# A change to a kernel

A Trainium2 kernel in raw Bass. Each change is traced through the code before it is run; then its result is given, and at the end why.

## The inputs

From the reference program:

~~~python
kernel_name = 'mk_flamingo_gated_d1_seqx_r8_ed53b6'
~~~

The reference program's inputs, by name, type and shape:

~~~text
x: float32 [32, 64, 256]
ctx_2048: float32 [32, 64, 256]
mask_BxS2_bk0: bool [32, 64]
g_xattn: float32 [1]
g_ffn: float32 [1]
L0_ffn_gate_w: float32 [16, 256]
L0_ffn_w1: float32 [16, 352, 256]
L0_ffn_w2: float32 [16, 256, 176]
L0_ffn_shared_w1: float32 [704, 256]
L0_ffn_shared_w2: float32 [256, 352]
~~~

## The kernel

This version passes the check below. Parts that the changes do not touch are left out, as marked.

~~~python
from contextlib import ExitStack
import concourse.bass as bass
from concourse import mybir
B, S, M, D = 32, 64, 64, 256
P = 128
N = B * S
T = N // P
BT = P // S
KC = D // P
G = 4
NGRP = T // G
GT = G * P
E, I, TOPK = 16, 176, 6
IC = 2
IR = I // IC
SI = 352
SC = -(-SI // P)
W1C = KC * 2 * I
ROW = D + E
U = 8
R = 4
ST = (TOPK * N + E * (P - 1)) // P
SW = -(-ST // U) * U
EPS = 1e-5
MASKED = -1e30 * D ** 0.5
AHEAD = 3
C_IDENT, C_IOTA, C_TRI, C_K128, C_ID1, C_PAD, C_END = 0, 128, 256, 384, 400, 416, 417
RAW2 = 3
LATE2 = 6
BY_POOL2 = (0, 1, 2, 3)
HOT = 4
def srows(c):
    return min(P, SI - c * P)
def sparse_block(nc, x, ctx_n, ctx_t, mask, gates, gate_w, w1, w1s, w2, w2s, consts, sel, out):
    f32, f32r, f16 = mybir.dt.float32, mybir.dt.float32r, mybir.dt.float16
    u8, i32, u32 = mybir.dt.uint8, mybir.dt.int32, mybir.dt.uint32
    ALU, ACT, AX = mybir.AluOpType, mybir.ActivationFunctionType, mybir.AxisListType
    rows_dram = nc.dram_tensor("rows_dram", (N + P, ROW), f32, kind="Internal").ap()
    sums = [nc.dram_tensor(f"sum_{k}", (N + P, D), f32, kind="Internal").ap() for k in "xy"]
    with ExitStack() as stack:
        def sem(name):
            return stack.enter_context(nc.semaphore(name))
        def allocator(s):
            return lambda name, shape, dt=f32: s.enter_context(nc.sbuf_tensor(name, shape, dt))
        sb = allocator(stack)
# ... lines 46 to 50 left out
        y = sb("y", [P, G, D])
        chosen = sb("chosen", [P, T, E], f16)
        slot_ids = sb("slot_ids", [P, SW], u32)
        tile_expert = sb("tile_expert", [1, SW], i32)
        gather_ids, scatter_ids = sb("gather_ids", [P, R], u32), sb("scatter_ids", [P, R], u32)
        iotas, tri = sb("iotas", [P, P, TOPK], f16), sb("tri", [P, P], f16)
        ones, zeros16 = sb("ones", [P, P], f16), sb("zeros16", [P, (T + 1) * E], f16)
        tiles_of, expert_of = sb("tiles_of", [P, E]), sb("expert_of", [P, 2])
        prefix = sb("prefix", [P, 2, 8 + E])
        wide = sb("wide", [P, 2, T * E])
        base = sb("base", [P, 2, E])
        places = sb("places", [P, T, 8])
        place_bits = sb("place_bits", [P, 3, T * 8], i32)
        tile_no, slot_no = sb("tile_no", [P, T, 8], f16), sb("slot_no", [P, T, 8], f16)
        first = ExitStack()
        sb = allocator(first)
        RAWC = max(W1C, SC * D)
        raw = sb("raw", [P, 4, RAWC])
        ctx_in, ctxT_in = sb("ctx_in", [P, G, D]), sb("ctxT_in", [P, G, KC, P])
        xn, xnT = sb("xn", [P, G, D]), sb("xnT", [P, G, KC, P])
        probs, probsT = sb("probs", [P, G, P]), sb("probsT", [P, G, P])
        W1sh, W1sl = sb("W1sh", [P, KC, 2 * SI], f32r), sb("W1sl", [P, KC, 2 * SI], f32r)
        W2sh, W2sl = sb("W2sh", [P, SC, D], f32r), sb("W2sl", [P, SC, D], f32r)
        gate_parts_r = sb("gate_parts_r", [P, KC, 2, E], f32r)
        Gh, Gl = gate_parts_r[:, :, 0, :], gate_parts_r[:, :, 1, :]
        raw_gate = sb("raw_gate", [P, KC, E])
        mask_words = sb("mask_words", [BT, T, P // 4], i32)
        mask_in = mask_words[:, :, :].bitcast(u8)
        any_valid, selector = sb("any_valid", [BT, T]), sb("selector", [BT, P])
        bias, selector_r = sb("bias", [BT, T, P], f32r), sb("selector_r", [BT, P], f32r)
        valid_gate = sb("valid_gate", [P, T])
        x_in = sb("x_in", [P, 2, G, D])
        stats, moments = sb("stats", [P, 2, G, 6]), sb("moments", [P, 2, G, 2])
        newton, eps, shift = sb("newton", [P, 2, 8, G]), sb("eps", [P, G]), sb("shift", [P, G])
        small = sb("small", [P, 8, G])
        router = sb("router", [P, 3, G, E])
        rsmall = sb("rsmall", [P, 4, G])
        top8 = sb("top8", [P, G, 8])
        act_s = sb("act_s", [P, 2, GT])
        hsh, hsl = sb("hsh", [P, SC, GT], f32r), sb("hsl", [P, SC, GT], f32r)
        zero = sb("zero", [P, ROW])
        first.close()
        HOT_BYTES = 2 * HOT * TOPK * (P + 2 * SW)
        hot = ExitStack()
        sb = allocator(hot)
        hot_slot = sb("hot_slot", [P, HOT, P, TOPK], f16)
        hot_tile01 = sb("hot_tile01", [P, HOT, SW, TOPK], f16)
        hot_tile = sb("hot_tile", [P, HOT, SW, TOPK], f16)
        hot.close()
        later = ExitStack()
        sb = allocator(later)
        gated, hidden = sb("gated", [P, 2, I]), sb("hidden", [P, 2, I])
        hTh, hTl = sb("hTh", [IR, 2, IC, P], f32r), sb("hTl", [IR, 2, IC, P], f32r)
        sb("hot_rest", [P, HOT_BYTES // 4 - 4 * I - 4 * IC * P])
        raw2 = sb("raw2", [IR, RAW2, 2, IC * D])
        W2h, W2l = sb("W2h", [IR, E, IC, D], f32r), sb("W2l", [IR, E, IC, D], f32r)
        later.close()
        last = ExitStack()
        sb = allocator(last)
        part = sb("part", [P, NGRP, 2, G, D])
        last.close()
        bank = stack.enter_context(nc.psum_tensor("bank", [P, 8, 512], f32))
        xnT_ps = bank[:, 0:2, :].rearrange("p b (t c n) -> p (b t) c n", t=2, c=KC)
        read_ps = bank[:, 0:2, :].rearrange("p b (t n) -> p (b t) n", t=2)
        score_ps = bank[:, 2, :].rearrange("p (t n) -> p t n", t=G)
        x2T_ps = [bank[:, b, :].rearrange("p (t c n) -> p t c n", t=2, c=KC) for b in (0, 1)]
        logit_ps, last_logit_ps = (bank[:, b, 0:G * 2 * E].rearrange("p (t q e) -> p t q e", t=G, q=2) for b in (3, 2))
        outs_ps = [bank[:, b, :].rearrange("p (t n) -> p t n", t=2) for b in (3, 6)]
        gate_ps, up_ps = [bank[:, 4, :], bank[:, 6, :]], [bank[:, 5, :], bank[:, 7, :]]
        valid_ps = bank[:, 7, 0:T]
        rank_ps = bank[:, 0, 0:(T + 1) * E].rearrange("p (t e) -> p t e", e=E)
        inverse_ps = bank[:, 1, 0:SW]
        expert_ps = bank[0:1, 2, 0:P]
        gT_ps, gu_ps, hT_ps, y_ps = bank[:, 0:2, :], bank[:, 2:4, :], bank[:, 4:6, :], bank[:, 6:8, :]
        consts_in, x_arrived, ctx_arrived = sem("consts_in"), sem("x_arrived"), sem("ctx_arrived")
        raw_in = [sem(f"raw_in_{k}") for k in range(4)]
        raw2_in = [sem(f"raw2_in_{k}") for k in range(RAW2)]
        x2_stored, rows_stored, weights_stored, pads_stored = (
            sem("x2_stored"), sem("rows_stored"), sem("weights_stored"), sem("pads_stored"))
        shared_stored = [sem("shared_stored_0"), sem("shared_stored_1")]
        gates_made, valid_reduced, valid_spread, valid_made, bias_made, routing_consts, zero_made, gate_parts = (
            sem("gates_made"), sem("valid_reduced"), sem("valid_spread"), sem("valid_made"), sem("bias_made"),
            sem("routing_consts"), sem("zero_made"), sem("gate_parts"))
# ... lines 134 to 137 left out
        high2_made, low2_made = sem("high2_made"), [sem("low2_by_vector"), sem("low2_by_pool")]
# ... lines 139 to 146 left out
        logits_done, logits_shifted, route_exp, weights_made = (
            sem("logits_done"), sem("logits_shifted"), sem("route_exp"), sem("weights_made"))
# ... lines 149 to 152 left out
        ranked, places_made = sem("ranked"), sem("places_made")
# ... lines 154 to 169 left out
        def wait(eng, s, value):
            if not (isinstance(value, int) and value <= 0):
                eng.wait_ge(s, value)
        def groups(eng, body):
            body(0)
            with eng.Fori(1, NGRP - 2) as n:
                body(n)
            body(NGRP - 2, front=False)
# ... lines 178 to 184 left out
                experts = turn(i)
                for k in range(U):
                    step(i * U + k, k, i, experts)
            experts = turn(last)
            for k in range(ST - last * U + AHEAD):
                step(last * U + k, k, last, experts)
        turns_made = [0]
        def turn_experts(eng, i, before):
            turns_made[0] += 1
            regs = [eng.alloc_register(f"expert_{turns_made[0]}_{q}") for q in range(before + U)]
            eng.load(regs, tile_expert[0:1, bass.ds(i * U - before, len(regs))])
            return {q - before: bass.RuntimeValue.of_register_unchecked(reg, min_val=0, max_val=E - 1)
                    for q, reg in enumerate(regs)}
        def high2(act, q):
            act.wait_ge(raw2_in[q % RAW2], 16 * (q // RAW2 + 1))
            nc.scalar.copy(W2h[:, 2 * q:2 * q + 2, :, :].rearrange("p e c n -> p (e c n)"),
                           raw2[:, q % RAW2, :, :].rearrange("p e n -> p (e n)")).then_inc(high2_made, 1)
        def low2(eng, engine, q):
            eng.wait_ge(high2_made, q + 1)
            at = slice(2 * q, 2 * q + 2)
            engine.tensor_tensor(W2l[:, at, :, :].rearrange("p e c n -> p (e c n)"),
                                 raw2[:, q % RAW2, :, :].rearrange("p e n -> p (e n)"),
                                 W2h[:, at, :, :].bitcast(f32).rearrange("p e c n -> p (e c n)"),
                                 ALU.subtract).then_inc(low2_made[q in BY_POOL2], 1)
        def shared_low(eng, engine, g, c):
            eng.wait_ge(s_high_made, 3 * g + c + 1)
            r = srows(c)
            engine.tensor_tensor(hsl[0:r, c, :], act_s[0:r, c % 2, :], hsh[0:r, c, :].bitcast(f32), ALU.subtract
                                 ).then_inc(s_low_made if c < 2 else s_last_low_made, 1)
        @block.sync
        def _(sp):
            def load_x(g):
                wait(sp, moments_made[0], g)
                wait(sp, x2_stored, (g - 1) * 16)
                wait(sp, x2n_made, g - 1)
                sp.dma_start(x_in[:, g % 2, :, :],
                             x[bass.ds(g * GT, GT), :].rearrange("(t p) d -> p t d", p=P)).then_inc(x_arrived, 16)
            def load_ctx(g):
                wait(sp, readout_done, g)
                sp.dma_start(ctxT_in[:, :, :, :], ctx_t[:, bass.ds(g * G, G), :, :]).then_inc(ctx_arrived, 16)
                sp.dma_start(ctx_in[:, :, :], ctx_n[bass.ds(g * GT, GT), :].rearrange("(t p) d -> p t d", p=P)
                             ).then_inc(ctx_arrived, 16)
            def load_piece(k, src, cols, made):
                wait(sp, low_made, made)
                sp.dma_start(raw[:, k, 0:cols], src).then_inc(raw_in[k], 16)
            def store_x2(g):
                sp.wait_ge(moments_made[1], g + 1)
                sp.dma_start(sums[0][bass.ds(g * GT, GT), :].rearrange("(t p) d -> p t d", p=P),
                             x_in[:, g % 2, :, :]).then_inc(x2_stored, 16)
            def store_x2n(g):
                sp.wait_ge(x2n_made, g + 1)
                sp.dma_start(rows_dram[bass.ds(g * GT, GT), 0:D].rearrange("(t p) d -> p t d", p=P),
                             rows[:, :, 0:D]).then_inc(rows_stored, 16)
            def store_weights(g):
                sp.wait_ge(weights_made, g + 1)
                sp.dma_start(rows_dram[bass.ds(g * GT, GT), D:ROW].rearrange("(t p) d -> p t d", p=P),
                             rows[:, :, D:ROW]).then_inc(weights_stored, 16)
            def store_shared(g, h):
                sp.wait_ge(s_out_made, 2 * g + h + 1)
                sp.dma_start(sums[1][bass.ds(g * GT + h * 2 * P, 2 * P), :].rearrange("(t p) d -> p t d", p=P),
                             y[:, 2 * h:2 * h + 2, :]).then_inc(shared_stored[h], 16)
            def second_weights(pieces):
                sp.wait_ge(moments_made[1], NGRP)
                for q in pieces:
                    if q >= RAW2:
                        before = q - RAW2
                        pool = before in BY_POOL2
                        sp.wait_ge(low2_made[pool], sum((p in BY_POOL2) == pool for p in range(before + 1)))
                    sp.dma_start(raw2[:, q % RAW2, :, :], w2[:, 2 * q:2 * q + 2, :]).then_inc(raw2_in[q % RAW2], 16)
            load_x(0)
            for dst, src in ((const[:, :], consts), (mask_words[:, :, :], mask), (selector[:, :], sel),
# ... lines 256 to 268 left out
            load_ctx(1)
            store_x2(0)
            store_x2n(0)
            load_x(2)
            load_piece(2, w1[3, :, :], W1C, 3)
            def body(n):
                for k in range(4):
                    sp.wait_ge(low_made, n * 4 + 4 + k)
                    sp.dma_start(raw[:, (3 + k) % 4, 0:W1C], w1[n * 4 + 4 + k, :, :]).then_inc(raw_in[(3 + k) % 4], 16)
                    if k == 1 and n + 2 < NGRP:
                        load_ctx(n + 2)
                store_x2(n + 1)
                store_x2n(n + 1)
                if n + 3 < NGRP:
                    load_x(n + 3)
                store_weights(n)
                store_shared(n, 0)
                store_shared(n, 1)
            for n in range(NGRP - 1):
                body(n)
            second_weights(range(RAW2))
            store_weights(NGRP - 1)
            store_shared(3, 0)
            store_shared(3, 1)
            second_weights(range(RAW2, E // 2))
            for k in range(R):
                sp.wait_ge(scattered[k], 16 * len(range(k, ST, R)))
            for g in range(NGRP):
                for a in range(2):
                    sp.dma_start(part[:, g, a, :, :],
                                 sums[a][g * GT:(g + 1) * GT, :].rearrange("(t p) d -> p t d", p=P)
                                 ).then_inc(parts_in[g], 16)
            for g in range(NGRP):
                sp.wait_ge(summed, g + 1)
                sp.dma_start(out[g * GT:(g + 1) * GT, :].rearrange("(t p) d -> p t d", p=P),
                             part[:, g, 0, :, :]).then_inc(out_stored, 16)
            sp.wait_ge(out_stored, 16 * NGRP)
        @block.tensor
        def _(pe):
            def split_product(dst, lh, ll, rh, rl, start, stop):
                nc.tensor.matmul(dst, lh, rh, start=start, stop=False)
                nc.tensor.matmul(dst, lh, rl, start=False, stop=False)
                return nc.tensor.matmul(dst, ll, rh, start=False, stop=stop)
            def transpose_xn(g):
                pe.wait_ge(xn_made, g + 1)
                wait(pe, moments_made[1], g)
                for t in range(G):
                    for c in range(KC):
                        end = nc.tensor.transpose(xnT_ps[:, t, c, :], xn[:, t, c * P:(c + 1) * P], identity)
                end.then_inc(xnT_done, 1)
# ... lines 319 to 329 left out
            def transpose_probs(g):
                pe.wait_ge(exp_made, g + 1)
                for t in range(G):
                    end = nc.tensor.transpose(score_ps[:, t, :], probs[:, t, :], identity)
                end.then_inc(probsT_done, 1)
            def readout(g):
                pe.wait_ge(probsT_made, g + 1)
                for t in range(G):
                    end = nc.tensor.matmul(read_ps[:, t, :], probsT[:, t, :], ctx_in[:, t, :], start=True, stop=True)
                end.then_inc(readout_done, 1)
            def transpose_x2n(g, h):
                pe.wait_ge(xnT_made, min(g + 2, NGRP) if isinstance(g, int) else g + 2)
                pe.wait_ge(x2n_made, g + 1)
                for t in range(2):
                    for c in range(KC):
                        end = nc.tensor.transpose(x2T_ps[h][:, t, c, :], rows[:, 2 * h + t, c * P:(c + 1) * P], identity)
                end.then_inc(x2T_done, 1)
            def logits(g, into=logit_ps):
                pe.wait_ge(xTl_made, 2 * g + 2)
                if into is logit_ps:
                    wait(pe, s_out_made, 2 * g - 1)
                for t in range(G):
                    for n, (a, c) in enumerate((a, c) for a in (xTh, xTl) for c in range(KC)):
                        end = nc.tensor.matmul(into[:, t, :, :], a[:, c * GT + t * P:c * GT + (t + 1) * P],
                                               gate_parts_r[:, c, :, :], start=n == 0, stop=n == 2 * KC - 1)
                end.then_inc(logits_done, 1)
            def shared_up(g, c, parts=(0, 1)):
                pe.wait_ge(xTl_made, 2 * g + 2)
                if c == 1:
                    wait(pe, s_out_made, 2 * g)
                wait(pe, s_act_made, 3 * g + c - 1)
                r = srows(c)
                for dst, at in [((gate_ps[c % 2], 0), (up_ps[c % 2], SI))[q] for q in parts]:
                    for k in range(KC):
                        a = slice(at + c * P, at + c * P + r)
                        tok = slice(k * GT, (k + 1) * GT)
                        end = split_product(dst[0:r, :], W1sh[:, k, a], W1sl[:, k, a], xTh[:, tok], xTl[:, tok],
                                            k == 0, k == KC - 1)
                if 1 in parts:
                    end.then_inc(s_up_done, 1)
            def shared_down(g, h):
                pe.wait_ge(s_low_made, 2 * g + 2)
                pe.wait_ge(s_last_low_made, g + 1)
                if h == 0:
                    pe.wait_ge(route_exp, g + 1)
                else:
                    pe.wait_ge(s_act_made, 3 * g + 2)
                for t in range(2):
                    for c in range(SC):
                        r, tok = srows(c), slice((2 * h + t) * P, (2 * h + t + 1) * P)
                        end = split_product(outs_ps[h][:, t, :], hsh[0:r, c, tok], hsl[0:r, c, tok],
                                            W2sh[0:r, c, :], W2sl[0:r, c, :], c == 0, c == SC - 1)
                end.then_inc(s_down_done, 1)
            pe.wait_ge(consts_in, 16 * 5)
            transpose_xn(0)
            pe.wait_ge(bias_made, 1)
            pe.wait_ge(gate_parts, 2)
            scores(0)
            pe.wait_ge(valid_reduced, 1)
            nc.tensor.matmul(valid_ps, selector[:, :], any_valid[:, :], start=True, stop=True).then_inc(valid_spread, 1)
            transpose_probs(0)
            readout(0)
            transpose_xn(1)
            pe.wait_ge(valid_made, 1)
            def body(n, front=True):
                logits(n)
                shared_up(n, 0, (0,))
                transpose_probs(n + 1)
                shared_up(n, 0, (1,))
                readout(n + 1)
                shared_up(n, 1)
                shared_up(n, 2)
                if front:
                    transpose_xn(n + 2)
                transpose_x2n(n + 1, 0)
                transpose_x2n(n + 1, 1)
                if front:
                    scores(n + 2)
                if not front:
                    logits(NGRP - 1, last_logit_ps)
                shared_down(n, 0)
                shared_down(n, 1)
            transpose_x2n(0, 0)
            transpose_x2n(0, 1)
            pe.wait_ge(bias_made, 2)
            scores(1)
            pe.wait_ge(low_made, 3)
            groups(pe, body)
            n = NGRP - 1
            pe.wait_ge(routing_consts, 1)
            pe.wait_ge(weights_made, NGRP)
            nc.tensor.matmul(bank[:, 0, 0:(T + 1) * E], ones[:, :], zeros16[:, :], start=True, stop=False)
            nc.tensor.matmul(bank[:, 0, 0:T * E], tri[:, :], chosen[:, :, :].rearrange("p t e -> p (t e)"),
                             start=False, stop=False)
            for t in range(T):
                later_tiles = chosen[:, t:t + 1, :].to_broadcast([P, T - t, E])
                end = nc.tensor.matmul(rank_ps[:, t + 1:T + 1, :], ones[:, :], later_tiles,
                                       start=False, stop=t == T - 1)
            end.then_inc(ranked, 1)
            def use_hot(t):
                if t % 2:
                    pe.wait_ge(hot_made, t + 1)
                else:
                    pe.wait_ge(hot_scaled, t // 2 + 1)
                for r in range(TOPK):
                    end = nc.tensor.matmul(inverse_ps, hot_slot[:, t % HOT, :, r], hot_tile[:, t % HOT, :, r],
                                           start=t == 0 and r == 0, stop=t == T - 1 and r == TOPK - 1)
                end.then_inc(hot_used, 1)
            shared_up(n, 0)
            shared_up(n, 1)
            use_hot(0)
            use_hot(1)
            shared_up(n, 2)
            for t in range(2, 6):
# ... lines 444 to 446 left out
            pe.wait_ge(expert_counted, 1)
            nc.tensor.matmul(expert_ps, expert_of[:, 1:2], identity, start=True, stop=True).then_inc(expert_turned, 1)
            for t in range(6, T):
                use_hot(t)
            def step(j, k, i, experts):
                static = isinstance(j, int)
                def transpose_rows(j1, k1, i1):
                    pe.wait_ge(gathered[k1], i1 * 16 + 16)
                    wait(pe, c_xTl_made, j1 - 1)
                    for c in range(KC):
                        end = nc.tensor.transpose(gT_ps[:, k1 % 2, c * P:(c + 1) * P],
                                                  rows[:, k1 % R, c * P:(c + 1) * P], identity)
                    end.then_inc(c_xT_done, 1)
                if static and j == 0:
                    transpose_rows(0, 0, 0)
                if not static or j + 1 < ST:
                    transpose_rows(j + 1, (k + 1) % R, i * (U // R) + (k + 1) // R)
                if not static or j < ST:
                    e = experts[k]
                    pe.wait_ge(c_xTl_made, j + 1)
                    wait(pe, c_hidden_made, j - 1)
                    for c in range(KC):
                        at = slice((k % 2) * 2 * P + c * P, (k % 2) * 2 * P + (c + 1) * P)
                        end = split_product(gu_ps[:, k % 2, 0:2 * I], xTh[:, at], xTl[:, at],
                                            W1h[:, bass.ds(e, 1), c, :].rearrange("p e n -> p (e n)"),
                                            W1l[:, bass.ds(e, 1), c, :].rearrange("p e n -> p (e n)"),
                                            c == 0, c == KC - 1)
                    end.then_inc(c_up_done, 1)
                if static and j == 1:
                    pe.wait_ge(low2_made[False], E // 2 - len(BY_POOL2))
                    pe.wait_ge(low2_made[True], len(BY_POOL2))
                if (not static) or 1 <= j <= ST:
                    k1 = (k - 1) % R
                    pe.wait_ge(c_hidden_made, j)
                    wait(pe, c_hTl_made, j - 2)
                    for c in range(IC):
                        end = nc.tensor.transpose(hT_ps[0:IR, k1 % 2, c * P:(c + 1) * P],
                                                  hidden[:, k1 % 2, c * IR:(c + 1) * IR], identity)
                    end.then_inc(c_hT_done, 1)
                if (not static) or 2 <= j <= ST + 1:
                    k2 = (k - 2) % R
                    e = experts[k - 2]
                    pe.wait_ge(c_hTl_made, j - 1)
                    wait(pe, c_y_made, j - 3)
                    for c in range(IC):
                        end = split_product(y_ps[:, k2 % 2, 0:D], hTh[:, k2 % 2, c, :], hTl[:, k2 % 2, c, :],
                                            W2h[:, bass.ds(e, 1), c, :].rearrange("p e n -> p (e n)"),
                                            W2l[:, bass.ds(e, 1), c, :].rearrange("p e n -> p (e n)"),
                                            c == 0, c == IC - 1)
                    end.then_inc(c_down_done, 1)
            pe.wait_ge(expert_made, 1)
            pe.wait_ge(ids_made, 1)
            pe.wait_ge(s_out_made, 2 * NGRP)
            slot_tiles(pe, step, lambda i: turn_experts(pe, i, 0 if isinstance(i, int) and i == 0 else R))
        @block.scalar
        def _(act):
            def copy_xnT(g):
                act.wait_ge(xnT_done, g + 1)
                nc.scalar.copy(xnT[:, :, :, :].rearrange("p t c n -> p (t c n)"),
                               bank[:, 0:2, :].rearrange("p b n -> p (b n)")).then_inc(xnT_made, 1)
            def norm_x(g):
                act.wait_ge(shift_made, g)
                for t in range(G):
                    end = nc.scalar.activation(xn[:, t, :], x_in[:, bass.ds(g % 2, 1), t, :].rearrange("p g d -> p (g d)"),
                                               ACT.Identity, bias=shift[:, t:t + 1], scale=newton[:, 0, 7, t:t + 1])
                end.then_inc(xn_made, 1)
            def exp_scores(g):
                act.wait_ge(max_made, g + 1)
                for t in range(G):
                    end = nc.scalar.activation(probs[:, t, :], score_ps[:, t, :], ACT.Exp, bias=small[:, 1, t:t + 1],
                                               scale=D ** -0.5, accum_out=small[:, 2, t:t + 1])
                end.then_inc(exp_made, 1)
            def copy_probsT(g):
                act.wait_ge(probsT_done, g + 1)
                nc.scalar.copy(probsT[:, :, :].rearrange("p t n -> p (t n)"), bank[:, 2, :]).then_inc(probsT_made, 1)
            def high_x2n(g, h):
                act.wait_ge(x2T_done, 2 * g + h + 1)
                nc.scalar.copy(xTh[:, :].rearrange("p (c t n) -> p t c n", c=KC, t=G)[:, 2 * h:2 * h + 2, :, :],
                               x2T_ps[h]).then_inc(xTh_made, 1)
            def exp_logits(g):
                act.wait_ge(logits_shifted, g + 1)
                nc.scalar.activation(router[:, 0, :, :], router[:, 1, :, :], ACT.Exp).then_inc(route_exp, 1)
            def shared_tanh(g, c):
                act.wait_ge(s_up_done, 3 * g + c + 1)
                if c == 0:
                    wait(act, s_last_low_made, g)
                else:
                    wait(act, s_low_made, 2 * g + c - 1)
                r = srows(c)
                nc.scalar.activation(act_s[0:r, c % 2, :], gate_ps[c % 2][0:r, :], ACT.Tanh, scale=0.5
                                     ).then_inc(s_tanh_made, 1)
            def shared_high(g, c):
                act.wait_ge(s_act_made, 3 * g + c + 1)
                if c == 0:
                    wait(act, s_down_done, 2 * g)
                r = srows(c)
                nc.scalar.copy(hsh[0:r, c, :], act_s[0:r, c % 2, :]).then_inc(s_high_made, 1)
            def shared_out(g, h):
                act.wait_ge(s_down_done, 2 * g + h + 1)
                wait(act, shared_stored[h], g * 16)
                nc.scalar.copy(y[:, 2 * h:2 * h + 2, :], outs_ps[h]).then_inc(s_out_made, 1)
            def high(k, dst, cols, value):
                act.wait_ge(raw_in[k], value)
                nc.scalar.copy(dst, raw[:, k, 0:cols]).then_inc(high_made, 1)
            def high_expert(e, k, value):
                high(k, W1h[:, bass.ds(e, 1), :, :].rearrange("p e c n -> p (e c n)"), W1C, value)
            act.wait_ge(consts_in, 16 * 5)
            nc.scalar.activation(gate_tanh[:, :], gates_in[:, :], ACT.Tanh).then_inc(gates_made, 1)
            nc.scalar.copy(Gh, raw_gate[:, :, :])
            nc.scalar.copy(selector_r[:, :], selector[:, :]).then_inc(gate_parts, 1)
            copy_xnT(0)
            high(0, W1sh[:, 0, :], 2 * SI, 16)
# ... lines 559 to 565 left out
            def body(n, front=True):
                def expert(k):
                    high_expert(n * 4 + 4 + k, (3 + k) % 4, n * 16 + (32 if k == 0 else 48))
                exp_logits(n)
                copy_probsT(n + 1)
                shared_tanh(n, 0)
                shared_high(n, 0)
                expert(0)
                if front:
                    norm_x(n + 2)
                shared_tanh(n, 1)
                expert(1)
                shared_tanh(n, 2)
                if front:
                    copy_xnT(n + 2)
                high_x2n(n + 1, 0)
                high_x2n(n + 1, 1)
                shared_high(n, 1)
                shared_high(n, 2)
                expert(2)
                if front:
                    exp_scores(n + 2)
                expert(3)
                shared_out(n, 0)
                shared_out(n, 1)
            high_x2n(0, 0)
            high_x2n(0, 1)
            exp_scores(1)
            for k in range(1, 4):
                high_expert(k, (3 + k) % 4, 32)
            groups(act, body)
            n = NGRP - 1
            def scale_hot(t):
                act.wait_ge(hot_made, t + 1)
                if t >= HOT:
                    act.wait_ge(hot_used, t - HOT + 1)
                nc.scalar.activation(hot_tile[:, t % HOT, :, :], hot_tile01[:, t % HOT, :, :], ACT.Copy,
                                     scale=const[:, C_ID1 + t:C_ID1 + t + 1]).then_inc(hot_scaled, 1)
            exp_logits(n)
            shared_tanh(n, 0)
            shared_high(n, 0)
            scale_hot(0)
            shared_tanh(n, 1)
            shared_high(n, 1)
            scale_hot(2)
            scale_hot(4)
            shared_tanh(n, 2)
            shared_high(n, 2)
            scale_hot(6)
            shared_out(n, 0)
            shared_out(n, 1)
            act.wait_ge(expert_turned, 1)
            nc.scalar.copy(tile_expert[:, :], expert_ps[:, 0:SW]).then_inc(expert_made, 1)
            for t in range(8, T, 2):
                scale_hot(t)
                high2(act, t // 2 - 4)
            for q in range(T // 2 - 4, LATE2):
                high2(act, q)
            def step(j, k, i, experts):
                static = isinstance(j, int)
                def high_rows(j1, k1):
                    act.wait_ge(c_xT_done, j1 + 1)
                    nc.scalar.copy(xTh[:, (k1 % 2) * 2 * P:(k1 % 2 + 1) * 2 * P], gT_ps[:, k1 % 2, 0:2 * P]
                                   ).then_inc(c_xTh_made, 1)
                if static and j == 0:
                    high_rows(0, 0)
                if not static or j + 1 < ST:
                    high_rows(j + 1, k + 1)
                if static and j == 0:
                    for q in range(LATE2, E // 2):
                        high2(act, q)
                if not static or j < ST:
                    act.wait_ge(c_up_done, j + 1)
                    nc.scalar.activation(gated[:, k % 2, :], gu_ps[:, k % 2, 0:I], ACT.Tanh, scale=0.5
                                         ).then_inc(c_tanh_made, 1)
                if (not static) or 1 <= j <= ST:
                    act.wait_ge(c_hT_done, j)
                    nc.scalar.copy(hTh[:, (k - 1) % 2, :, :], hT_ps[0:IR, (k - 1) % 2, 0:IC * P].rearrange(
                        "p (c n) -> p c n", c=IC)).then_inc(c_hTh_made, 1)
                if (not static) or 2 <= j <= ST + 1:
                    k2 = (k - 2) % R
                    act.wait_ge(c_down_done, j - 1)
                    wait(act, scattered[k2], (i * (U // R) + (k - 2) // R) * 16)
                    nc.scalar.copy(y[:, k2, :], y_ps[:, k2 % 2, 0:D]).then_inc(c_y_made, 1)
            act.wait_ge(shared_stored[0], 16 * NGRP)
            act.wait_ge(shared_stored[1], 16 * NGRP)
            slot_tiles(act, step)
        @block.vector
        def _(dve):
            def chained(ins, value):
                ins.then_inc(vector_step, 1)
                dve.wait_ge(vector_step, value)
            def chain_over():
                dve.sem_clear(vector_step)
            def x_tile(g, t):
                return x_in[:, bass.ds(g % 2, 1), t, :].rearrange("p g d -> p (g d)")
# ... lines 662 to 687 left out
            def norm(g, k, dst):
                dve.wait_ge(rstd_made[k], g + 1)
                for t in range(G):
                    end = nc.vector.tensor_scalar(dst[:, t, 0:D],
                                                  x_tile(g, t),
                                                  moments[:, k, t, 0:1], newton[:, k, 7, t:t + 1],
                                                  ALU.subtract, ALU.mult)
                return end
            def norm_x(g):
                norm(g, 0, xn).then_inc(xn_made, 1)
            def score_max(g):
                dve.wait_ge(scored, g + 1)
                chained(nc.vector.tensor_reduce(out=small[:, 0, :], in_=score_ps, axis=AX.X, op=ALU.max), 1)
                nc.vector.tensor_scalar(small[:, 1, :], small[:, 0, :], -(D ** -0.5), None, ALU.mult
                                        ).then_inc(max_made, 1)
                chain_over()
# ... lines 704 to 715 left out
            def norm_x2(g):
                wait(dve, rows_stored, g * 16)
                norm(g, 1, rows).then_inc(x2n_made, 1)
            def low_x2n(g, h):
                dve.wait_ge(xTh_made, 2 * g + h + 1)
                view = [a.rearrange("p (c t n) -> p t c n", c=KC, t=G)[:, 2 * h:2 * h + 2, :, :]
                        for a in (xTl[:, :], xTh[:, :].bitcast(f32))]
                for t in range(2):
                    end = nc.vector.tensor_tensor(view[0][:, t, :, :], x2T_ps[h][:, t, :, :], view[1][:, t, :, :],
                                                  ALU.subtract)
                end.then_inc(xTl_made, 1)
            def route(g, logit_ps=logit_ps):
# ... lines 728 to 750 left out
                nc.vector.scalar_tensor_tensor(out=rows[:, :, D:ROW], in0=router[:, 1, :, :], scalar=half_tanh[:, :],
                                               in1=now, op0=ALU.mult, op1=ALU.mult).then_inc(weights_made, 1)
                chain_over()
            def shared_act(g, c):
# ... lines 755 to 775 left out
            def ids(ring, j1, k1, made):
                nc.vector.tensor_copy(ring[:, k1:k1 + 1], slot_ids[:, bass.ds(j1, 1)]).then_inc(made, 1)
            dve.wait_ge(x_arrived, 16)
            moments_of(0, 0)
            rstd_here(0, 0)
            norm_x(0)
            def make_bias(tiles):
                nc.vector.tensor_scalar(bias[:, tiles, :], mask_in[:, tiles, :], 1.0, -MASKED, ALU.subtract, ALU.mult
                                        ).then_inc(bias_made, 1)
            dve.wait_ge(consts_in, 16 * 5)
            make_bias(slice(0, G))
            nc.vector.tensor_reduce(out=any_valid[:, :], in_=mask_in, axis=AX.X, op=ALU.max).then_inc(valid_reduced, 1)
            dve.wait_ge(gate_parts, 1)
            nc.vector.tensor_tensor(Gl, raw_gate[:, :, :], Gh.bitcast(f32), ALU.subtract
# ... lines 790 to 804 left out
            nc.vector.memset(prefix[:, :, :], 0.0)
            nc.vector.memset(zeros16[:, :], 0.0).then_inc(routing_consts, 1)
            attend(0)
            moments_of(1, 0)
            rstd_here(0, 1)
            norm_x2(0)
            def body(n, front=True):
                if front:
                    dve.wait_ge(x_arrived, n * 16 + 48)
                    dve.sem_inc(x_seen, 1)
                    moments_of(0, n + 2)
                route(n)
                shared_act(n, 0)
                attend(n + 1)
                moments_of(1, n + 1)
                rstd_here(n + 1, 1)
                norm_x2(n + 1)
                shared_act(n, 1)
                shared_act(n, 2)
                low_x2n(n + 1, 0)
                low_x2n(n + 1, 1)
                shared_low(dve, nc.vector, n, 2)
                if front:
                    score_max(n + 2)
# ... lines 829 to 833 left out
            route(n, last_logit_ps)
            dve.wait_ge(ranked, 1)
            over = wide[:, 0, :].rearrange("p (e k) -> p e k", e=E)
            chained(nc.vector.tensor_tensor(over, rank_ps[:, T, :].unsqueeze(2).to_broadcast([P, E, T]),
# ... lines 838 to 893 left out
            def step(j, k, i, experts):
                static = isinstance(j, int)
                def low_rows(j1, k1):
                    dve.wait_ge(c_xTh_made, j1 + 1)
                    at = slice((k1 % 2) * 2 * P, (k1 % 2 + 1) * 2 * P)
                    nc.vector.tensor_tensor(xTl[:, at], gT_ps[:, k1 % 2, 0:2 * P], xTh[:, at].bitcast(f32),
                                            ALU.subtract).then_inc(c_xTl_made, 1)
                if static and j == 0:
                    low_rows(0, 0)
                if not static or j + 1 < ST:
                    low_rows(j + 1, k + 1)
                if static and j == 0:
                    for q in range(LATE2, E // 2):
                        low2(dve, nc.vector, q)
                if not static or j < ST:
                    dve.wait_ge(c_tanh_made, j + 1)
                    e = experts[k]
                    g = gated[:, k % 2, :]
                    nc.vector.scalar_tensor_tensor(out=g, in0=g, scalar=1.0, in1=gu_ps[:, k % 2, 0:I],
                                                   op0=ALU.add, op1=ALU.mult).then_inc(c_gated_made, 1)
                    dve.wait_ge(c_gated_made, j + 1)
                    nc.vector.scalar_tensor_tensor(out=hidden[:, k % 2, :], in0=g, scalar=rows[:, k % R, bass.ds(e + D, 1)],
                                                   in1=gu_ps[:, k % 2, I:2 * I], op0=ALU.mult, op1=ALU.mult
                                                   ).then_inc(c_hidden_made, 1)
                if not static or j + R < ST:
                    ids(gather_ids, j + R, k % R, gather_ids_made)
                if (not static) or 2 <= j <= ST + 1:
                    wait(dve, scattered[(k - 2) % R], (i * (U // R) + (k - 2) // R) * 16)
                if (not static) or 1 <= j <= ST:
                    k1 = (k - 1) % 2
                    dve.wait_ge(c_hTh_made, j)
                    nc.vector.tensor_tensor(hTl[:, k1, :, :], hT_ps[0:IR, k1, 0:IC * P].rearrange("p (c n) -> p c n", c=IC),
                                            hTh[:, k1, :, :].bitcast(f32), ALU.subtract).then_inc(c_hTl_made, 1)
                if (not static) or 2 <= j <= ST + 1:
                    k2 = (k - 2) % R
                    ids(scatter_ids, j - 2, k2, scatter_ids_made)
# ... lines 930 to 935 left out
        def _(pool):
            def rstd(g):
                n = newton[:, 0, :, :]
                step = [0]
                def chained(ins):
                    step[0] += 1
                    ins.then_inc(pool_step, 1)
                    pool.wait_ge(pool_step, step[0])
                pool.wait_ge(moments_made[0], g + 1)
                chained(nc.gpsimd.tensor_tensor(n[:, 0, :], moments[:, 0, :, 1], eps[:, :], ALU.add))
                nc.gpsimd.tensor_scalar(n[:, 1, :], n[:, 0, :], -0.5, None, ALU.mult)
# ... lines 947 to 954 left out
                chained(nc.gpsimd.tensor_tensor(n[:, 3, :], n[:, 7, :], moments[:, 0, :, 0], ALU.mult))
                nc.gpsimd.tensor_scalar(shift[:, :], n[:, 3, :], -1.0, None, ALU.mult).then_inc(shift_made, 1)
                pool.sem_clear(pool_step)
            def low(dst, k, high, cols, value):
                pool.wait_ge(high_made, value)
                nc.gpsimd.tensor_tensor(dst, raw[:, k, 0:cols], high, ALU.subtract).then_inc(low_made, 1)
            def low_expert(e, k, value):
                low(W1l[:, bass.ds(e, 1), :, :].rearrange("p e c n -> p (e c n)"), k,
                    W1h[:, bass.ds(e, 1), :, :].bitcast(f32).rearrange("p e c n -> p (e c n)"), W1C, value)
            nc.gpsimd.memset(eps[:, :], EPS).then_inc(pool_step, 1)
            pool.wait_ge(pool_step, 1)
            pool.sem_clear(pool_step)
            rstd(1)
            for k in range(2):
                low(W1sl[:, k, :], k, W1sh[:, k, :].bitcast(f32), 2 * SI, k + 1)
            low(W2sl[:, :, :].rearrange("p c n -> p (c n)"), 2, W2sh[:, :, :].bitcast(f32).rearrange("p c n -> p (c n)"),
                SC * D, 3)
            for k in range(4):
                low_expert(k, (3 + k) % 4, 4 + k)
            def body(n, front=True):
                def expert(k):
                    low_expert(n * 4 + 4 + k, (3 + k) % 4, n * 4 + 8 + k)
                if front:
                    rstd(n + 2)
                shared_low(pool, nc.gpsimd, n, 0)
                expert(0)
                expert(1)
                shared_low(pool, nc.gpsimd, n, 1)
                expert(2)
                expert(3)
            groups(pool, body)
            for c in range(2):
                shared_low(pool, nc.gpsimd, NGRP - 1, c)
            for q in BY_POOL2:
                low2(pool, nc.gpsimd, q)
            def no_wait_in_dma():
                pool.sem_inc(dma_allowed, 1)
            def gather(j, k):
                pool.wait_ge(gather_ids_made, j + 1)
                no_wait_in_dma()
                nc.gpsimd.indirect_dma_start(
                    out=rows[:, k, :], out_offset=None, in_=rows_dram,
                    in_offset=bass.IndirectOffsetOnAxis(ap=gather_ids[:, k:k + 1], axis=0),
                    bounds_check=N + P - 1).then_inc(gathered[k], 16)
            def step(j, k, i, experts):
                static = isinstance(j, int)
                if static and j == 0:
                    for q in range(AHEAD):
                        gather(q, q)
                if not static or j + AHEAD < ST:
                    wait(pool, c_hidden_made, j)
                    gather(j + AHEAD, (k + AHEAD) % R)
                if not static or j >= 3:
                    k3 = (k - 3) % R
                    wait(pool, scattered[(k - 5) % R], (i * (U // R) + (k - 5) // R + 1) * 16)
                    pool.wait_ge(scatter_ids_made, j - 2)
                    pool.wait_ge(c_y_made, j - 2)
                    no_wait_in_dma()
                    nc.gpsimd.indirect_dma_start(
                        out=sums[k3 % 2], out_offset=bass.IndirectOffsetOnAxis(ap=scatter_ids[:, k3:k3 + 1], axis=0),
                        in_=y[:, k3, :], in_offset=None, bounds_check=N + P - 1,
                        compute_op=ALU.add).then_inc(scattered[k3], 16)
            pool.wait_ge(ids_made, 1)
            pool.wait_ge(pads_stored, 16 * 3)
            pool.wait_ge(rows_stored, 16 * NGRP)
            pool.wait_ge(weights_stored, 16 * NGRP)
            pool.wait_ge(x2_stored, 16 * NGRP)
            for h in range(2):
                pool.wait_ge(shared_stored[h], 16 * NGRP)
            slot_tiles(pool, step)
def kernel(x, ctx_2048, mask_BxS2_bk0, g_xattn, g_ffn, L0_ffn_gate_w, L0_ffn_w1, L0_ffn_w2,
# ... lines 1026 to 1056 left out
    args = {k: nc.dram_tensor("in_" + k, a.shape, mybir.dt.from_np(a.dtype), kind="ExternalInput").ap()
            for k, a in arrays.items()}
    out = nc.dram_tensor("out", (N, D), mybir.dt.float32, kind="ExternalOutput").ap()
# ... lines 1060 to 1063 left out
~~~

## The check

Each version is built for the chip and then run in the instruction-level simulator with its race detector on. The run must end, and the outputs must be finite and agree with the reference within bounds. A version can fail by a data race, a semaphore race, a deadlock, NaN or inf, wrong values, a read of memory that it has not written, or a refusal by the build. The simulator fills memory that was never written with NaN and refuses most reads of bytes that still belong to an earlier tile. The race detector takes semaphore waits and drains, with what follows from them, as order. Queue order serves between TensorE's matmuls and transposes, except in the row-tile case below; on another engine it does not order a compute instruction's write after an earlier compute instruction's read, whatever the distance. It also counts as data races, when nothing orders them, two engines on one PSUM bank and 32-partition quadrant, reads included; two matmuls from different row tiles of one tiling mode into one bank and quadrant; and two Pool instructions in which different Q7 cores both read or both write the same 16 partitions, the cores being counted from each operand's start partition. A wait on an engine's compute instruction covers its earlier compute instructions. Most reads of SBUF or PSUM bytes last written under another tensor's name are refused, padding included.

## Change 1, to the kernel above

~~~diff
--- before.py
+++ after.py
@@ -26,8 +26,8 @@
 AHEAD = 3
 C_IDENT, C_IOTA, C_TRI, C_K128, C_ID1, C_PAD, C_END = 0, 128, 256, 384, 400, 416, 417
 RAW2 = 3
-LATE2 = 6
-BY_POOL2 = (0, 1, 2, 3)
+LATE2 = 7
+BY_POOL2 = (0, 1, 2, 3, 4)
 HOT = 4
 def srows(c):
     return min(P, SI - c * P)
@@ -281,12 +281,13 @@
                 store_x2n(n + 1)
                 if n + 3 < NGRP:
                     load_x(n + 3)
+                if n + 2 == NGRP:
+                    second_weights(range(RAW2))
                 store_weights(n)
                 store_shared(n, 0)
                 store_shared(n, 1)
             for n in range(NGRP - 1):
                 body(n)
-            second_weights(range(RAW2))
             store_weights(NGRP - 1)
             store_shared(3, 0)
             store_shared(3, 1)
@@ -391,6 +392,17 @@
             readout(0)
             transpose_xn(1)
             pe.wait_ge(valid_made, 1)
+            def rank():
+                pe.wait_ge(routing_consts, 1)
+                pe.wait_ge(weights_made, NGRP)
+                nc.tensor.matmul(bank[:, 0, 0:(T + 1) * E], ones[:, :], zeros16[:, :], start=True, stop=False)
+                nc.tensor.matmul(bank[:, 0, 0:T * E], tri[:, :], chosen[:, :, :].rearrange("p t e -> p (t e)"),
+                                 start=False, stop=False)
+                for t in range(T):
+                    later_tiles = chosen[:, t:t + 1, :].to_broadcast([P, T - t, E])
+                    end = nc.tensor.matmul(rank_ps[:, t + 1:T + 1, :], ones[:, :], later_tiles,
+                                           start=False, stop=t == T - 1)
+                end.then_inc(ranked, 1)
             def body(n, front=True):
                 logits(n)
                 shared_up(n, 0, (0,))
@@ -408,6 +420,8 @@
                 if not front:
                     logits(NGRP - 1, last_logit_ps)
                 shared_down(n, 0)
+                if not front:
+                    rank()
                 shared_down(n, 1)
             transpose_x2n(0, 0)
             transpose_x2n(0, 1)
@@ -416,16 +430,6 @@
             pe.wait_ge(low_made, 3)
             groups(pe, body)
             n = NGRP - 1
-            pe.wait_ge(routing_consts, 1)
-            pe.wait_ge(weights_made, NGRP)
-            nc.tensor.matmul(bank[:, 0, 0:(T + 1) * E], ones[:, :], zeros16[:, :], start=True, stop=False)
-            nc.tensor.matmul(bank[:, 0, 0:T * E], tri[:, :], chosen[:, :, :].rearrange("p t e -> p (t e)"),
-                             start=False, stop=False)
-            for t in range(T):
-                later_tiles = chosen[:, t:t + 1, :].to_broadcast([P, T - t, E])
-                end = nc.tensor.matmul(rank_ps[:, t + 1:T + 1, :], ones[:, :], later_tiles,
-                                       start=False, stop=t == T - 1)
-            end.then_inc(ranked, 1)
             def use_hot(t):
                 if t % 2:
                     pe.wait_ge(hot_made, t + 1)
@@ -586,8 +590,14 @@
                 if front:
                     exp_scores(n + 2)
                 expert(3)
+                if not front:
+                    exp_logits(NGRP - 1)
+                    high2(act, 0)
+                    high2(act, 1)
                 shared_out(n, 0)
                 shared_out(n, 1)
+                if not front:
+                    high2(act, 2)
             high_x2n(0, 0)
             high_x2n(0, 1)
             exp_scores(1)
@@ -601,9 +611,9 @@
                     act.wait_ge(hot_used, t - HOT + 1)
                 nc.scalar.activation(hot_tile[:, t % HOT, :, :], hot_tile01[:, t % HOT, :, :], ACT.Copy,
                                      scale=const[:, C_ID1 + t:C_ID1 + t + 1]).then_inc(hot_scaled, 1)
-            exp_logits(n)
             shared_tanh(n, 0)
             shared_high(n, 0)
+            high2(act, 3)
             scale_hot(0)
             shared_tanh(n, 1)
             shared_high(n, 1)
@@ -618,8 +628,9 @@
             nc.scalar.copy(tile_expert[:, :], expert_ps[:, 0:SW]).then_inc(expert_made, 1)
             for t in range(8, T, 2):
                 scale_hot(t)
-                high2(act, t // 2 - 4)
-            for q in range(T // 2 - 4, LATE2):
+                if t in (8, 12):
+                    high2(act, t // 4 + 2)
+            for q in range(6, LATE2):
                 high2(act, q)
             def step(j, k, i, experts):
                 static = isinstance(j, int)
@@ -983,10 +994,10 @@
                 expert(2)
                 expert(3)
             groups(pool, body)
-            for c in range(2):
-                shared_low(pool, nc.gpsimd, NGRP - 1, c)
             for q in BY_POOL2:
                 low2(pool, nc.gpsimd, q)
+                if q >= len(BY_POOL2) - 3 and q < len(BY_POOL2) - 1:
+                    shared_low(pool, nc.gpsimd, NGRP - 1, q - len(BY_POOL2) + 3)
             def no_wait_in_dma():
                 pool.sem_inc(dma_allowed, 1)
             def gather(j, k):
~~~

### Trace

1. Hunks in order.
 - Constants: `LATE2` 6→7, `BY_POOL2` gains 4.
 - SP: `second_weights(range(RAW2))` moves into `body(2)`, before `store_weights(2)`; touches `raw2` slots 0 to 2 and `raw2_in`.
 - PE: the ranking matmuls become `rank()`, called between `shared_down(2, 0)` and `shared_down(2, 1)`; bank 0, `ranked`. The old block goes.
 - ACT: `exp_logits(3)`, `high2` 0 and 1 come before `shared_out(2, 0)`, and `high2` 2 after `shared_out(2, 1)`; W2h, `high2_made`.
 - ACT tail: `exp_logits(n)` removed, `high2(act, 3)` after `shared_high(3, 0)`; then q = 4, 5 at t = 8, 12, and q = 6.
 - Pool: `low2` q = 0..4, with `shared_low` 0 and 1 after q = 2 and 3.

2. Constants. ACT makes q = 0,1 | 2 | 3 | 4,5 | 6, and q = 7 in `step`: all eight, in order, so `high2_made` stays q + 1. Pool takes 0..4. DVE's low2 calls before its step loop are in omitted lines; the printed one covers `range(LATE2, 8)`, that is q = 7. PE waits for 3 from Vector and 5 from Pool, which fits 5, 6, 7.

3. `rank()` on bank 0. It overwrites `x2T_ps[0]`, last read by `high_x2n(3, 0)` and `low_x2n(3, 0)`. `logits(NGRP - 1, last_logit_ps)` before it has `pe.wait_ge(xTl_made, 2 * g + 2)`, value 8, so both readers are done. `shared_down` writes banks 3 and 6, so no open accumulation group in bank 0 is disturbed. Both waits travelled with the block. This place holds.

4. Does the moved `exp_logits(3)` close a cycle with `rank()`? It waits for `logits_shifted` 4 from DVE's `route(3)` (partly left out), fed by `logits(3)`, which PE issues before `shared_down(2, 0)`. That last one needs `route_exp` 3 only. `rank()` needs `weights_made` 4, which follows `route_exp` 4. ACT gives this before its `shared_out(2, *)`. No cycle in the printed lines.

5. Early `raw2` loads. Byte offsets from the shared base of `first`, `hot` and `later` are formed as follows. ST = 14320 // 128 = 111 and SW = 112, so HOT_BYTES = 48 * (128 + 224) = 16896. `gated` through `hot_rest` fills exactly that: 1408 + 1408 + 2048 + 2048 + 9984 = 16896. `raw2` is 3 * 2 * 512 * 4 = 12288 bytes, at 16896 to 29184. In `first`: `raw` 0 to 12288, `ctx_in` to 16384, `ctxT_in` to 20480, `xn` to 24576, `xnT` to 28672, `probs` to 30720, `probsT` to 32768, `W1sh` (5632) to 38400, `W1sl` to 44032. So `raw2` lies over `ctxT_in`, `xn`, `xnT` and 512 bytes of `probs`. The DMA waits `moments_made[1]` 4, signalled after `attend(3)` in DVE order. `attend` is partly left out, but printed `readout(3)` feeds it; no later group reads those tensors. Nothing printed contradicts this load.

6. What does the early `high2` overwrite? W2h begins at 29184, 2048 bytes an expert, 4096 a piece.
 - q = 0: 29184 to 33280, partitions 0 to 87.
 - q = 1: 33280 to 37376.
 - q = 2: 37376 to 41472.
 `W1sh` begins at 32768. Piece 0 covers its first 512 bytes, `W1sh[0:88, 0, 0:128]`. Piece 1 lies wholly inside `W1sh`, and piece 2 covers its end and the start of `W1sl`. Are those weights dead? `shared_up(n, 0)`, `(n, 1)` and `(n, 2)` for n = 3 still follow `groups(pe, body)`, and read `W1sh[:, k, a]` with a = 0:128 first. They are live.

7. Order of that pair. Earlier reads, `shared_up(2, *)`, are covered: ACT's `shared_tanh(2, 2)` waited `s_up_done` 9. For the later read, PE's waits from `rank()` up to `shared_up(3, 0)` are `xTl_made` 8, `s_act_made` 8, `routing_consts` 1, `weights_made` 4, plus those of `shared_down(2, 1)`. The `route_exp` 4 behind `weights_made` is signalled by the ACT instruction before `high2(act, 0)`, so it does not cover that copy. `s_out_made` 6 would cover it, but `if c == 1: wait(pe, s_out_made, 2 * g)` comes only at c = 1. `high2_made` is not awaited by PE. Hence ACT's write of W2h pieces 0 and 1 and PE's read of `W1sh` at `shared_up(3, 0)` are unordered: a data race on the same SBUF bytes. At c = 1 the read is ordered after the write and meets another tensor's bytes.

8. In the old order these copies came after `act.wait_ge(expert_turned, 1)`, which PE raises after `shared_up(n, 2)`. The moved calls lost that cover.

9. `high2(act, 3)` after `shared_high(3, 0)`. It waits `raw2_in[0]` ≥ 16 * (3 // 3 + 1) = 32. Slot 0's second load is issued by `second_weights(range(RAW2, E // 2))`, which SP reaches after `store_shared(3, 0)` and `store_shared(3, 1)`. Those wait `s_out_made` 7 and 8, from ACT's `shared_out(3, *)`, queued behind `high2(act, 3)`. SP waits for ACT and ACT for SP: a certain deadlock, if the run gets that far.

10. Pool. `low2` q = 0, 1, 2 precede `shared_low(3, 0)`. W2l begins at 61952, so pieces 0 to 2 reach 74240, across `x_in`, `moments`, `router` and, from 71808, `act_s`. Piece 2 spans 70144 to 74240 and so overwrites `act_s` half 0, while `shared_low(3, 0)` afterwards reads `act_s[0:r, 0, :]`. Pieces 0 and 1 cover `x_in`, whose `store_x2(3)` has no printed order before them on Pool. These are further overlays of live data.

11. Ranking. The hang in step 9 leaves PE free: `shared_up(3, 0)` needs nothing from `high2` 3 or from SP's blocked stores, and the early copies run before it. The unordered accesses of step 7 are met before the queues stall, and are unordered on every schedule. A refused read of another tensor's bytes is the rival at that same access, and the deadlock is the rival if races were reported only after the run. The forecast is a data race between ACT's W2h copy and PE's `W1sh` read.

Verdict before the run: it fails with a data race (chance of passing: 2 in 100).

### Result

The version failed with a data race.

~~~text
RaceCondition: Single-core race (core 0)
WRITE(W2l) without proper synchronization with prior op READ(x_in) that updates x2_stored to 64, but this WRITE only waited on x2_stored >= 48. The prior op is SDMA packets on HWDGE queue of SP (qSPDynamicHW) engines 0,1,2,3,4,5,6,7,8,9,10,11,12,13,14,15 (#51 on engine 0).
Prior Instruction I-142 :  SP DMACopy wait:S[moments2_made]>=4 out=[dt.float32@sum_x_set+393216:[[256, 128], [32768, 4], [1, 256]]] in=[dt.float32@x_in_set+1024:[[2048, 128], [256, 4], [1, 256]]] queue=qSPDynamicHW mode=Copy oob_is_err=True cce_op=AluOpType.bypass single_packet=False ant_dge_precooked=True  update:S[x2_stored]+=16
Current Instruction I-4130 :  PL TensorTensor wait:S[high2_made]>=2 out=[dt.float32r@W2l_set+1024:[[8192, 88], [1, 1024]]] in=[dt.float32@raw2_set+1024:[[3072, 88], [1, 1024]], dt.float32@W2h_set+1024:[[8192, 88], [1, 1024]]] op=AluOpType.subtract  update:S[low2_by_pool]++1
~~~

## Trying a fix

Step 10 found this: I-4130 is Pool's `low2` piece 1; I-142 is `store_x2(3)`, needing `x2_stored` 64. Copies after `expert_turned` inherit `shared_stored` 48, queued behind that store, and cure steps 7 and 9. Pool must finish `shared_low` first.

~~~diff
--- before.py
+++ after.py
@@ -593,10 +593,6 @@
                 if not front:
                     exp_logits(NGRP - 1)
-                    high2(act, 0)
-                    high2(act, 1)
                 shared_out(n, 0)
                 shared_out(n, 1)
-                if not front:
-                    high2(act, 2)
             high_x2n(0, 0)
             high_x2n(0, 1)
@@ -614,5 +610,4 @@
             shared_tanh(n, 0)
             shared_high(n, 0)
-            high2(act, 3)
             scale_hot(0)
             shared_tanh(n, 1)
@@ -627,4 +622,6 @@
             act.wait_ge(expert_turned, 1)
             nc.scalar.copy(tile_expert[:, :], expert_ps[:, 0:SW]).then_inc(expert_made, 1)
+            for q in range(4):
+                high2(act, q)
             for t in range(8, T, 2):
                 scale_hot(t)
@@ -995,8 +992,8 @@
                 expert(3)
             groups(pool, body)
+            for c in range(2):
+                shared_low(pool, nc.gpsimd, NGRP - 1, c)
             for q in BY_POOL2:
                 low2(pool, nc.gpsimd, q)
-                if q >= len(BY_POOL2) - 3 and q < len(BY_POOL2) - 1:
-                    shared_low(pool, nc.gpsimd, NGRP - 1, q - len(BY_POOL2) + 3)
             def no_wait_in_dma():
                 pool.sem_inc(dma_allowed, 1)
~~~

Every W2h and W2l piece now follows `shared_out(3, 1)` and `expert_turned`, so `W1sh`, `x_in` and `act_s` are dead, and SP can issue the second `raw2` loads. The early loads, `rank()` and `exp_logits(3)` stay. The new split needs Vector to do pieces 5 and 6 in left-out lines, likely through the constants; piece 6 also overlies `zero`, whose store likely sits on SP's queue. Those two are the main risk, and passing is more likely than not. Chance of passing: 80 in 100.

The patched version passed the check.

The pass confirms that the patched order leaves no race and no deadlock in the simulator; the patched version was not run on a chip. The patch cures the fault by letting the copies inherit the old cover. It gives up the early `high2` copies of pieces 0 to 3 and the interleaved `low2`, and keeps the early loads, `rank()` and `exp_logits`. No hunk was tested alone. Vector's pieces 5 and 6 and the issuer of the `zero` store were guesses at left-out lines.

## Why change 1 failed

Bytes may be reused only after every reader under their old name has finished, a store included. The message names Pool's `low2` piece 1 and the store from `x_in` slot 1: the wait covered `x2_stored` 48, and the store ends at 64. By the Trainium skill's DMA page the full completion count proves the end. Within one queue of one engine a later packet's write also comes after an earlier packet's read, so the full count of a later DMA on that queue serves too if it uses every engine of the store. An 88-partition `raw2` load uses 11 engines and a 128-partition store 16, so `raw2_in` is no substitute. Before the change, the `shared_out(3, h)` waits for `shared_stored` 48 gave the cover: those stores follow `store_x2(3)` on SP's queue and use all 16 engines. A chip can store corrupted x2 rows; not run.

The trace in hindsight. The reported pair was not the one ranked first, though step 10 names it: "whose `store_x2(3)` has no printed order before them on Pool". That step decides the case, and its overlaps recount correctly. The gap concerns slot 1, under piece 1, since slot 0 belongs to the earlier `store_x2(2)`.

Step 11 is false in "a data race between ACT's W2h copy and PE's `W1sh` read": the detector reported Pool's `W2l` write against SP's `x_in` read. The step 7 overlap still recounts as a second fault: piece 0 covers `W1sh` from 32768 to 33280, and piece 1 from there to 37376. The patched version removes it by copying after `expert_turned`.

Step 9's cycle also stands in the failing code, though no run reached it. The patched version has `high2(act, 3)` after `shared_out(3, 1)`, which frees SP to issue that load. Step 10's `act_s` overwrite goes with both `shared_low` calls put ahead of `low2`. Steps 4 and 5 lean on partly omitted `route` and `attend`.

To carry over. When weight loads or copies move earlier over aliased SBUF, give every old tensor under each destination piece its last reader, outgoing DMAs included, and require order after that reader has finished. For an outgoing DMA, its own full count proves this. The full count of a later DMA on the same queue proves it too if that DMA uses every engine of the earlier one.
